# A change to a kernel

A Trainium2 kernel in raw Bass. Each change is traced through the code before it is run; then its result is given, and at the end why.

## The inputs

The reference program's inputs, by name, type and shape:

~~~text
x: float32 [64, 64, 256]
ctx_2048: float32 [64, 64, 256]
L0_attn_Wq: float32 [256, 2048]
L0_attn_Wk: float32 [256, 2048]
L0_attn_Wv: float32 [256, 2048]
L0_attn_Wb: float32 [256, 16]
L0_attn_bb: float32 [16]
L0_attn_Wg: float32 [256, 2048]
L0_attn_Wo: float32 [2048, 256]
L0_attn_qconv_w: float32 [2048, 4]
L0_attn_qconv_b: float32 [2048]
L0_attn_kconv_w: float32 [2048, 4]
L0_attn_kconv_b: float32 [2048]
L0_attn_qn_w: float32 [128]
L0_attn_qn_b: float32 [128]
L0_attn_kn_w: float32 [128]
L0_attn_kn_b: float32 [128]
L0_xattn_w: float32 [256]
L0_xattn_u: float32 [256]
L0_ffn_router_weight: float32 [8, 256]
L0_ffn_router_bias: float32 [8]
L0_ffn_gate_up_proj: float32 [8, 256, 512]
L0_ffn_gate_up_proj_bias: float32 [8, 512]
L0_ffn_down_proj: float32 [8, 256, 256]
L0_ffn_down_proj_bias: float32 [8, 256]
L1_attn_wq: float32 [256, 256]
L1_attn_wk: float32 [256, 64]
L1_attn_wv: float32 [256, 64]
L1_attn_wo: float32 [256, 256]
L1_attn_sink: float32 [1, 16, 1, 1]
L1_xattn_Wq: float32 [256, 256]
L1_xattn_bq: float32 [256]
L1_xattn_Wk: float32 [256, 256]
L1_xattn_bk: float32 [256]
L1_xattn_Wv: float32 [256, 256]
L1_xattn_bv: float32 [256]
L1_xattn_Wo: float32 [256, 256]
L1_xattn_bo: float32 [256]
L1_ffn_ln1_w: float32 [256]
L1_ffn_ln2_w: float32 [256]
L1_ffn_Wq: float32 [256, 256]
L1_ffn_Wk: float32 [256, 256]
L1_ffn_Wv: float32 [256, 256]
L1_ffn_Wo: float32 [256, 256]
L1_ffn_A: float32 [256, 16]
L1_ffn_B: float32 [16, 1024]
L1_ffn_W_in_base: float32 [1024, 256]
L1_ffn_W_up_base: float32 [1024, 256]
L1_ffn_W_down: float32 [256, 1024]
~~~

## The kernel

This version passes the check below. Parts that the changes do not touch are left out, as marked.

~~~python
from contextlib import ExitStack
import concourse.bass as bass
from concourse import mybir
F32 = mybir.dt.float32
BF16 = mybir.dt.bfloat16
F32R = mybir.dt.float32r
ALU = mybir.AluOpType
ACT = mybir.ActivationFunctionType
P = 128
SEQ = 64
SEQS = 64
D = 256
DC = D // P
TOK = SEQS * SEQ
TILES = TOK // P
BT = 4
BLK = BT * P
# ... lines 18 to 20 left out
KW = 4
# ... lines 22 to 40 left out
        before = isinstance(self.n, int) and self.n + d < 0
# ... lines 42 to 59 left out
def linear_attention(nc, new_sem, x_sb, ident, x_in, w_qk, w_v, w_g, w_o, w_taps, w_beta, b_beta, ln_cols, qk_parts, g_parts, o_parts, v_parts, decays):
# ... lines 61 to 63 left out
    with ExitStack() as ctx:
        def sb(name, shape, dt=F32):
            return ctx.enter_context(nc.sbuf_tensor("a_" + name, shape, dt))
        def two(name, shape, dt=F32):
            return [sb(f"{name}{i}", shape, dt) for i in range(2)]
        def psum(name, shape, dt=F32):
            return ctx.enter_context(nc.psum_tensor("a_" + name, shape, dt))
# ... lines 71 to 78 left out
        neghalf, diag = sb("neghalf", [P, 2 * BT]), sb("diag", [P, BT, SEQ])
# ... lines 80 to 85 left out
        hst, hm = two("hst", [P, 2 * BT, 6]), two("hm", [P, 5, 2 * BT])
# ... lines 87 to 90 left out
        dr, dm, em, at = (two(n, [P, BT, SEQ]) for n in ("dr", "dm", "em", "at"))
# ... lines 92 to 94 left out
        X, Y = psum("X", [P, 2, BLK]), psum("Y", [P, BT, D])
# ... lines 96 to 304 left out
        def _(pe):
# ... lines 306 to 382 left out
            def scores(a):
# ... lines 384 to 386 left out
                for i in range(BT):
                    for s in range(2):
                        part = slice((2 * i + s) * SEQ, (2 * i + s + 1) * SEQ)
# ... lines 390 to 457 left out
        def _(act):
# ... lines 459 to 489 left out
            def front(a, i):
# ... lines 491 to 495 left out
                nc.scalar.activation(c[i][p][:], PB[i][:], ACT.Identity, bias=taps[p][:, bias:bias + 1],
                                     scale=taps[p][:, tap + KW - 1:tap + KW]).then_inc(s_tap0, 1)
# ... lines 498 to 501 left out
            def normalise(a, i):
                m, q = a.index(1), a.q
                act.wait_ge(s_hnb, m + 1)
                for j in range(BT):
                    k = i * BT + j
                    nc.scalar.activation(nrm[i][q][:, j, :], TB[i][:, j, :], ACT.Identity, bias=hnb[q][:, k:k + 1],
                                         scale=hrs[q][:, k:k + 1]).then_inc(s_norm, 1)
            def leave(a, i):
                m, q = a.index(1), a.q
                act.wait_ge(s_bck, m * 2 + 1 + i)
                nc.scalar.activation(hat[i][q][:], PB[i][:], ACT.Identity, bias=lncol[:, 2 * i + 1:2 * i + 2],
                                     scale=lncol[:, 2 * i:2 * i + 1]).then_inc(s_hat, 1)
# ... lines 514 to 567 left out
        def _(dve):
# ... lines 569 to 604 left out
            def conv(a, i):
                m, p = a.index(2), a.p
                tap = (TAPQ, TAPK)[i]
                for k in range(KW - 2, -1, -1):
# ... lines 609 to 615 left out
                    nc.vector.scalar_tensor_tensor(out=acc, in0=src, scalar=taps[p][:, tap + k:tap + k + 1], in1=acc,
                                                   op0=ALU.mult, op1=ALU.add).then_inc(s_conv, 1)
# ... lines 618 to 621 left out
            def variance(m, p):
# ... lines 623 to 625 left out
                nc.vector.tensor_tensor(out=df, in0=me, in1=mo, op=ALU.subtract).then_inc(s_hmath, 1)
                nc.vector.scalar_tensor_tensor(out=m2, in0=Me, scalar=P * LN_EPS, in1=Mo, op0=ALU.add, op1=ALU.add).then_inc(s_hmath, 1)
# ... lines 628 to 630 left out
                nc.vector.scalar_tensor_tensor(out=hve[p][:], in0=m2, scalar=1.0 / P, in1=d2, op0=ALU.mult, op1=ALU.add).then_inc(s_hvar, 1)
# ... lines 632 to 639 left out
            def residual(blk, done):
                dve.wait_ge(s_y, done)
                for i in range(2):
                    xs = x_sb[:, bass.ds(blk * BT + 2 * i, 2), :]
                    nc.vector.tensor_tensor(out=xs, in0=Y[:, 2 * i:2 * i + 2, :], in1=xs, op=ALU.add).then_inc(s_yout, 1)
            def step(a):
# ... lines 646 to 660 left out
                if a.has(1):
                    dve.wait_ge(s_dm, a.index(2))
                    dve.wait_ge(dr_in[q], (a.pair(1) + 1) * 32)
                    nc.vector.tensor_tensor_scan(out=flat(em[q]), data0=flat(dr[q]), data1=flat(dm[q]), initial=0.0, op0=ALU.mult,
                                                 op1=ALU.add).then_inc(s_em, 1)
# ... lines 666 to 674 left out
def recurrence_and_experts(nc, new_sem, x_sb, ident, slots, wts, rows, outs, bias_rows, gu_parts, w_gu, w_down, b_experts, w_router, b_router,
                           ctx_in, wu_cols, w_kv, b_cross, kvd):
    E = 8
# ... lines 678 to 683 left out
    NS = DC * BLK // SEQ
    I2 = 2 * D
    with ExitStack() as ctx:
        def sb(name, shape, dt=F32):
            return ctx.enter_context(nc.sbuf_tensor("m_" + name, shape, dt))
        def some(n, name, shape, dt=F32):
            return [sb(f"{name}{i}", shape, dt) for i in range(n)]
        def psum(name, shape, dt=F32):
# ... lines 692 to 699 stand in the diff
        rw, rb, wuc, wc = sb("rw", [P, DC, E]), sb("rb", [P, E]), sb("wuc", [P, 2 * DC]), sb("wc", [P, 3, DC])
        neghalf, iota, start_at = sb("neghalf", [P, BT]), sb("iota", [P, E]), sb("start_at", [P, E])
        before, every = sb("before", [P, P], BF16), sb("every", [P, P], BF16)
        st, mv = some(2, "st", [P, BT, 6]), some(2, "mv", [P, BT, 2])
        ve, ng, rs, nm = (some(2, n, [P, BT]) for n in ("ve", "ng", "rs", "nm"))
        lg, mx8, ix8 = sb("lg", [P, BT, E]), sb("mx8", [P, BT, E]), sb("ix8", [P, BT, E], mybir.dt.uint32)
        ixf, te = sb("ixf", [P, TILES, 2]), sb("te", [P, 3, BT])
        sent_to, row_of = sb("sent_to", [P, TILES, 2], mybir.dt.uint32), sb("row_of", [P, TILES, 2])
        moved = sb("moved", [P, E])
        oh, picked = sb("oh", [P, 2, BT, E]), sb("picked", [P, 2, BT, E])
        both = sb("both", [P, BT, E], BF16)
        base, rank = some(2, "base", [P, E]), sb("rank", [P, BT, E])
# ... lines 712 to 718 left out
        def S(name):
            if name not in sems:
                sems[name] = new_sem("m_" + name)
            return sems[name]
        xh = some(2, "xh", [P, BT, D])
        with ExitStack() as rounds:
            def own(name, shape, dt=F32):
                return rounds.enter_context(nc.sbuf_tensor("m_" + name, shape, dt))
# ... lines 727 to 733 left out
        with ExitStack() as tiles:
            def own(name, shape, dt=F32):
                return tiles.enter_context(nc.sbuf_tensor("m_" + name, shape, dt))
# ... lines 737 to 747 left out
            HT, GA, UP = ([bank[:, k, :].rearrange("p (c n) -> p c n", c=DC) for k in range(2)] for bank in (TV, TK, TF))
# ... lines 749 to 756 left out
            def _(sp):
                sp.dma_start(wuc[:], wu_cols).then_inc(S("w_in"), 16)
                sp.dma_start(ctx_t[0][:], ctx_in[0:BLK, :].rearrange("(j p) d -> p j d", p=P)).then_inc(S("ctx_in"), 16)
                for dst, src in ((rw[:], w_router), (rb[:], b_router)):
                    sp.dma_start(dst, src).then_inc(S("w_in"), 16)
                sp.dma_start(b_in[:], b_cross).then_inc(S("b_in"), 16)
                sp.dma_start(wkv[:], w_kv).then_inc(S("kv_w"), 16)
                sp.dma_start(ctx_t[1][:], ctx_in[BLK:2 * BLK, :].rearrange("(j p) d -> p j d", p=P)).then_inc(S("ctx_in1"), 16)
                sp.wait_ge(S("b_split"), 5)
                for q in range(3):
                    sp.dma_start(bias_rows[q, :].rearrange("(p c) -> p c", p=P), b_piece[q][:]).then_inc(S("b_out"), 16)
                sp.wait_ge(S("b_out"), 16 * 3)
                sp.dma_start(bkv[:], bias_rows[:, 0:2 * D]).then_inc(S("kv_w"), 16)
# ... lines 770 to 780 left out
                sp.wait_ge(S("const"), 14)
                sp.dma_start(rows[E * ROOM:E * ROOM + ROWS, :].rearrange("(h p) d -> p h d", p=P),
                             zeros[:].unsqueeze(1).to_broadcast([P, 2, D])).then_inc(S("filled"), 16)
# ... lines 784 to 1082 left out
            def _(act):
# ... lines 1084 to 1088 left out
                def normalise(k, b, out, done):
                    act.wait_ge(S(f"nm{k}"), b + 1)
                    for j in range(BT):
                        nc.scalar.activation(out[:, j, :], x_sb[:, b * BT + j, :], ACT.Identity, bias=nm[k][:, j:j + 1],
                                             scale=rs[k][:, j:j + 1]).then_inc(S(done), 1)
# ... lines 1094 to 1190 left out
            def _(dve):
# ... lines 1192 to 1254 left out
                    nc.vector.tensor_tensor(out=both[:], in0=oh[:, 0], in1=oh[:, 1], op=ALU.add).then_inc(S("both"), 1)
# ... lines 1256 to 1361 left out
                def rows_low(i):
                    dve.wait_ge(S("x_hTe"), i + 1)
                    nc.vector.tensor_tensor(out=hT[i % 2][:, 1], in0=HT[i % 2], in1=hT[i % 2][:, 0].bitcast(F32),
                                            op=ALU.subtract).then_inc(S("x_hTl"), 1)
# ... lines 1366 to 1385 left out
                def result(i):
# ... lines 1387 to 1389 left out
                    nc.vector.scalar_tensor_tensor(out=ys[i % STORES][:], in0=bias_of[i % 4][:, 0:D].unsqueeze(1).to_broadcast([P, 2, D]),
                                                   scalar=2.0, in1=YB[i % 2], op0=ALU.mult, op1=ALU.add).then_inc(S("x_y"), 1)
# ... lines 1392 to 1401 left out
def layer_one(nc, new_sem, x_sb, ident, slots, wts, outs, kvd, bias_rows, a):
    H, HD = 16, 16
    G8 = P // HD
    SC = float(HD) ** -0.5
    F_ = 1024
    FT = F_ // P
    R = 16
# ... lines 1409 to 1411 left out
    KV = 4
    HQ = 4
    QKD = (H + KV) * HD
    AX = mybir.AxisListType.X
    FIRST = dict(G=-2, Dn=-1, D=0, Dt=1, En=1, E=2, Et=3, F=4, Ft=5, M=7, Md=8)
    with ExitStack() as ctx:
        def sb(name, shape, dt=F32):
            return ctx.enter_context(nc.sbuf_tensor("l_" + name, shape, dt))
        def psum(name, shape, dt=F32):
            return ctx.enter_context(nc.psum_tensor("l_" + name, shape, dt))
        counters = {}
        def S(name):
            if name not in counters:
# ... lines 1425 to 1431 stand in the diff
        fa, fb, lnw = sb("fa", [P, DC, R]), sb("fb", [R, F_]), sb("lnw", [P, 2 * DC])
        win, wup = (sb(n, [P, 2, DC, F_], F32R) for n in ("win", "wup"))
        wdn = sb("wdn", [P, FT, D])
        fb3 = sb("fb3", [3 * 32, F_], F32R)
        headmask = sb("headmask", [P, HQ])
        woa = sb("woa", [P, DC, R])
        cmask = sb("cmask", [P, G8, SEQ], BF16)
        identb = sb("identb", [P, P], BF16)
# ... lines 1440 to 1446 stand in the diff
        ve, rs = {k: sb("ve" + k, [P, 2]) for k in "DEF"}, {k: sb("rs" + k, [P, 2]) for k in "DEF"}
        ng, nm = {k: sb("ng" + k, [P, 1]) for k in "DEF"}, {k: sb("nm" + k, [P, 2]) for k in "DEF"}
        one, more = sb("one", [P, 1]), sb("more", [P, 1])
# ... lines 1450 to 1459 stand in the diff
        eT = sb("eT", [P, H // 2, P])
        kv, q = [sb(f"kv{k}", [P, 2, D]) for k in range(3)], sb("q", [P, D])
        prod = sb("prod", [P, H, H, HD])
        sco, se = sb("sco", [P, H, H]), sb("se", [P, 3, H])
        att, attT = sb("att", [P, D]), sb("attT", [P, DC, P])
        modT, gmT = sb("modT", [R, P]), sb("gmT", [R, P])
        gm3 = [sb(f"gm3{k}", [3 * 32, 2 * P], F32R) for k in range(2)]
# ... lines 1467 to 1470 left out
        SS = psum("SS", [P, 2, BLK])
        P0, P1, GA, UA, MI, EB = (psum(n, [P, BLK]) for n in ("P0", "P1", "GA", "UA", "MI", "EB"))
        block = ctx.enter_context(nc.Block())
        def tile(t):
            return bass.ds(t, 1)
        def started(n):
            return not isinstance(n, int) or n > 0
        def wait_if(eng, sem, n):
            if started(n):
                eng.wait_ge(sem, n)
        def cap(n):
            return min(n, TILES) if isinstance(n, int) else n
# ... lines 1483 to 1488 left out
        KX = HQ
        USES = {
            "EB": [("d_xT", "D", [("D_xT", 1, 1)]), ("d_av", "Dt", [("D_o", 1, 1)]), ("e_q", "E", [("E_q", 1, 1)]),
                   ("d_oT", "Dt", [("D_oT", 1, 1)]), ("d_wo", "Dt", [("D_x", 1, 1)]), ("d_v", "D", [("D_vb", 4, 4)]),
# ... lines 1493 to 1499 stand in the diff
            "GA": [("m_0", "M", [("M_silu", 2, 1)]), ("m_1", "M", [("M_silu", 2, 2)]), ("m_down", "Md", [("M_x", 1, 1)])],
            "UA": [("m_0", "M", [("M_hid", 2, 1)]), ("m_1", "M", [("M_hid", 2, 2)])],
        }
        WEIGHTS, D_WEIGHTS = 9, 6
# ... lines 1504 to 1511 stand in the diff
            sp.dma_start(raw_up, a["wup"]).then_inc(S("raw_in"), 16)
            for tensor, name in ((ewq, "ewq"), (ewo, "ewo"), (fwqk, "fwqk"), (fwv, "fwv"), (fb, "fb"), (lnw, "lnw"), (wdn, "wdn")):
                sp.dma_start(tensor[:], a[name]).then_inc(S("w_in"), 16)
            at = 2 * D
            for tensor in (ebq3, ebo3):
                sp.dma_start(tensor[:], bias_rows[:, at:at + D]).then_inc(S("w_in"), 16)
                at += D
            def load_kv(t):
                if t >= 3:
                    sp.wait_ge(S("E_pav"), H * (t - 2))
                sp.dma_start(kv[t % 3][:].rearrange("p k d -> p (k d)"), kvd[t * P:(t + 1) * P, :]).then_inc(S(f"kv_in{t % 3}"), 16)
            def store(t):
                sp.wait_ge(S("M_x"), t + 1)
                sp.dma_start(a["out"][bass.ds(t * P, P), :], x_sb[:, tile(t), :]).then_inc(S("stored"), 16)
# ... lines 1526 to 1528 left out
        def _(pool):
            nc.gpsimd.memset(cmask[:], 0.0).then_inc(S("masked"), 1)
            nc.gpsimd.memset(neghalf[:], -0.5).then_inc(S("masked"), 1)
# ... lines 1532 to 1536 left out
            def power(k, n):
                def piece(t):
                    pool.wait_ge(S(k + "_ve"), n * t + n)
                    nc.gpsimd.tensor_tensor(out=rs[k][:, 0:n], in0=ve[k][:, 0:n], in1=neghalf[:, 0:n], op=ALU.pow).then_inc(S(k + "_rs"), 1)
                return piece
            def products_qk(t):
# ... lines 1543 to 1545 left out
                qv = q[:].rearrange("p (h d) -> p h d", d=HD)
                kk = kv[t % 3][:, 0, :].rearrange("p (g d) -> p g d", d=HD)
                for h in range(H):
                    nc.gpsimd.tensor_tensor(out=prod[:, h], in0=qv[:, h:h + 1, :].to_broadcast([P, H, HD]), in1=kk,
                                            op=ALU.mult).then_inc(S("E_pqk"), 1)
            def products_av(t):
                pool.wait_ge(S("E_w"), t + 1)
                vv = kv[t % 3][:, 1, :].rearrange("p (d g) -> p d g", d=HD)
                for h in range(H):
# ... lines 1555 to 1573 stand in the diff
                uses = USES[bank]
                k = [u[0] for u in uses].index(use)
                i = t + FIRST[uses[k][1]]
                for back in range(1, 2 * len(uses) + 1):
# ... lines 1578 to 1580 left out
                    if not isinstance(before, int) or 0 <= before < TILES:
                        for sem, per, n in left:
                            pe.wait_ge(S(sem), per * before + n)
# ... lines 1584 to 1595 left out
                    last = nc.tensor.transpose(bank[:, c * P:(c + 1) * P], src[:, c * P:(c + 1) * P], ident)
                return last
            def scores(k):
                for half in range(2):
# ... lines 1600 to 1613 stand in the diff
                    last = nc.tensor.transpose(SS[:, j // 4, (j % 4) * P:(j % 4 + 1) * P], ex[k][:, 2 * j:2 * j + 2, :], ident)
                return last
            def weighted_values(k, bank):
                for j in range(H // 2):
# ... lines 1618 to 1625 left out
            def d_qk(t):
                pe.wait_ge(S("D_xT"), t + 1)
                free("P0", "d_qk", t)
                product(P0[:, 0:QKD], lambda c: xT["D"][:, c, :], lambda c: dwqk[:, c, :]).then_inc(S("D_pj"), 1)
            def d_qkT(t):
                pe.wait_ge(S("D_qk"), 2 * t + 2)
# ... lines 1632 to 1635 left out
            def d_v(t):
                free("EB", "d_v", t)
                product(EB[:, 0:64], lambda c: xT["D"][:, c, :], lambda c: dwv[:, c, :]).then_inc(S("D_pv"), 1)
            def d_s(t):
                pe.wait_ge(S("D_q"), t + 1)
                pe.wait_ge(S("D_kx"), KX * (t + 1))
# ... lines 1642 to 1656 left out
            def d_wo(t):
                pe.wait_ge(S("D_oT"), t + 1)
                free("EB", "d_wo", t)
                product(EB[:, 0:D], lambda c: oT["D"][:, c, :], lambda c: dwo[:, c, :]).then_inc(S("D_wo"), 1)
# ... lines 1661 to 1678 left out
            def f_zT(t):
                pe.wait_ge(S("F_xn"), t + 1)
                free("MI", "f_zT", t)
                turn(MI, xn["F"]).then_inc(S("F_zTp"), 1)
            def f_qk(t):
# ... lines 1684 to 1688 left out
            def f_v(t):
                free("P1", "f_v", t)
                product(P1[:, 0:D], lambda c: xT["F"][:, c, :], lambda c: fwv[:, c, :]).then_inc(S("F_pv"), 1)
            def f_s(t):
                pe.wait_ge(S("F_qk"), t + 1)
                pe.wait_ge(S("F_kx"), KX * (t + 1))
                free("SS", "f_s", t)
                scores("F").then_inc(S("F_s"), 1)
            def ft_eT(t):
                pe.wait_ge(S("F_exp"), t + 1)
                free("SS", "ft_eT", t)
                weights_T("F").then_inc(S("F_eTp"), 1)
            def ft_av(t):
# ... lines 1702 to 1704 left out
                weighted_values("F", MI).then_inc(S("F_av"), 1)
            def ft_oT(t):
                pe.wait_ge(S("F_o"), t + 1)
                free("MI", "ft_oT", t)
                turn(MI, o["F"]).then_inc(S("F_oTp"), 1)
            def ft_a(t):
# ... lines 1711 to 1714 left out
                product(MI[0:R, P:2 * P], lambda c: fa[:, c, :], lambda c: x2f[t % 2][:, c, :]).then_inc(S("F_ap"), 1)
            PASSES = [(c, i, j) for c in range(DC) for i, j in ((0, 0), (0, 1), (1, 0))]
            def m_half(half):
                def piece(t):
                    pair, part = divmod(t, 2)
                    if t == 0:
                        pe.wait_ge(S("w_low"), 3)
                    pe.wait_ge(S("F_gm3"), 3 * (2 * pair + 2))
                    pe.wait_ge(S("F_x2lo"), 2 * pair + 2)
                    for name, w, bank, done in (("GA", win, GA, "M_g"), ("UA", wup, UA, "M_u")):
                        free(name, f"m_{half}", t)
                        for k in range(2):
# ... lines 1727 to 1732 left out
                            if name == "GA":
                                last = nc.tensor.matmul(out, fb3[:, units], gm3[pair % 2][:], start=False, stop=True)
                        last.then_inc(S(done), 1)
                return piece
            def m_down(t):
                pe.wait_ge(S("M_hid"), 4 * (t // 2) + 4)
                free("GA", "m_down", t)
                for k in range(FT):
# ... lines 1741 to 1747 stand in the diff
                last = product(MI[:, m * R:(m + 1) * R], lambda c: fwo[:, c, m * P:(m + 1) * P], lambda c: fa[:, c, :])
            last.then_inc(S("woa_p"), 1)
            pe.wait_ge(S("woa"), 1)
            iterate(pe, [("M", m_half(0)), ("D", d_xT), ("E", e_xT), ("Dt", d_eT), ("D", d_qk), ("Dt", d_av), ("Ft", ft_eT), ("E", e_q),
                         ("F", f_zT), ("M", m_half(1)), ("Ft", ft_av), ("Dt", d_oT), ("D", d_qkT), ("Dt", d_wo), ("F", f_qk),
                         ("Ft", ft_oT), ("D", d_v), ("F", f_v), ("Ft", ft_a), ("D", d_s), ("Md", m_down), ("Et", et_aT), ("Et", et_wo),
                         ("F", f_s)])
        @block.scalar
        def _(act):
# ... lines 1757 to 1762 left out
            def normalise(k):
                n = 2 if k == "F" else 1
                def piece(t):
                    act.wait_ge(S(k + "_ng"), t + 1)
                    act.wait_ge(S(k + "_rs"), t + 1)
                    nc.scalar.activation(nm[k][:, 0:n], rs[k][:, 0:n], ACT.Identity, scale=ng[k][:]).then_inc(S(k + "_nm"), 1)
                    wait_if(act, S("F_zTp" if k == "F" else k + "_xTp"), t)
                    act.wait_ge(S(k + "_nm"), t + 1)
                    nc.scalar.activation(xn[k][:], x_sb[:, t, :], ACT.Identity, bias=nm[k][:, n - 1:n], scale=rs[k][:, n - 1:n]).then_inc(S(k + "_xn"), 1)
                return piece
            def f_residual(t):
                act.wait_ge(S("F_rs"), t + 1)
                nc.scalar.activation(more[:], rs["F"][:, 0:1], ACT.Identity, bias=one[:]).then_inc(S("F_more"), 1)
# ... lines 1776 to 1778 left out
                nc.scalar.activation(x_sb[:, t, :], x_sb[:, t, :], ACT.Identity, bias=nm["F"][:, 0:1], scale=more[:]).then_inc(S("F_res"), 1)
            def e_q(t):
                wait_if(act, S("E_pqk"), H * t)
                act.wait_ge(S("E_qp"), t + 1)
                nc.scalar.activation(q[:], EB[:, 0:D], ACT.Copy).then_inc(S("E_q"), 1)
# ... lines 1784 to 1790 stand in the diff
                    wait_if(act, S(k + "_av"), t)
                    wait_if(act, S(other + "_av"), cap(t + ahead))
                    act.wait_ge(S(k + "_eTp"), t + 1)
                    nc.scalar.activation(eT[:], SS[:].rearrange("p b (j n) -> p (b j) n", n=P), ACT.Copy).then_inc(S(k + "_eT"), 1)
                return piece
            def f_x1(t):
# ... lines 1797 to 1801 left out
                for c in range(DC):
                    nc.scalar.activation(xT["F"][:, c, :], MI[:, c * P:(c + 1) * P], ACT.Identity, scale=lnw[:, c:c + 1]).then_inc(S("F_x1"), 1)
            def f_x2(t):
# ... lines 1805 to 1808 left out
                for c in range(DC):
                    nc.scalar.activation(x2f[t % 2][:, c, :], MI[:, c * P:(c + 1) * P], ACT.Identity,
                                         scale=lnw[:, DC + c:DC + c + 1]).then_inc(S("F_x2"), 1)
# ... lines 1812 to 1822 left out
            def spread_keys(k, bank, filled):
                def piece(t):
# ... lines 1825 to 1827 left out
                    for h in range(HQ):
                        nc.scalar.activation(kx[k][:, :, :, h, :].rearrange("p c s n -> p (c s) n"), keys, ACT.Identity,
                                             scale=headmask[:, h:h + 1]).then_inc(S(k + "_kx"), 1)
# ... lines 1831 to 1847 left out
            def ft_mod(t):
                wait_if(act, S("F_gm"), t)
                act.wait_ge(S("F_ap"), t + 1)
                nc.scalar.activation(modT[:], MI[0:R, 0:P], ACT.Tanh).then_inc(S("F_mod"), 1)
            def ft_gm_hi(t):
# ... lines 1853 to 1855 left out
                for k in range(2):
                    nc.scalar.activation(gm3[t // 2 % 2][32 * k:32 * k + R, t % 2 * P:(t % 2 + 1) * P], gmT[:], ACT.Copy).then_inc(S("F_gm3"), 1)
            def m_tanh(half):
                def piece(t):
                    pair, part = divmod(t, 2)
# ... lines 1861 to 1864 left out
                    act.wait_ge(S("M_g"), 2 * t + half + 1)
                    unit = 4 * part + 2 * half
                    nc.scalar.activation(hid[pair % 2][:, unit:unit + 2, :], GA[:].rearrange("p (k n) -> p k n", k=2), ACT.Tanh,
                                         scale=0.5).then_inc(S("M_th"), 1)
                return piece
            def et_exp(t):
                act.wait_ge(S("E_sub"), t + 1)
                nc.scalar.activation(sco[:], sco[:], ACT.Exp).then_inc(S("E_exp"), 1)
            def split_high(t):
# ... lines 1874 to 1877 left out
                    nc.scalar.activation(w[:, 0], r, ACT.Copy).then_inc(S("w_high"), 1)
                act.wait_ge(S("w_in"), 16 * WEIGHTS)
                for k in range(2):
                    nc.scalar.activation(fb3[64 * k:64 * k + R, :], fb[:], ACT.Copy).then_inc(S("w_high"), 1)
# ... lines 1882 to 1888 stand in the diff
                          ("F", normalise("F")), ("F", f_x2), ("F", f_x1), ("Ft", weights_T("F", "D", 5)), ("E", e_q), ("F", f_x2hi),
                          ("M", m_tanh(1)), ("Dt", leave(oT["D"], EB, "D_oTp", "D_wo", "D_oT")), ("D", spread_keys("D", P1, "D_qkTp")),
                          ("D", queries("D", P1, "D_qkTp", "D_q")), ("Ft", leave(oT["F"], MI, "F_oTp", "F_ap", "F_oT")),
                          ("F", f_residual), ("F", spread_keys("F", P0, "F_pj")), ("Ft", ft_mod), ("D", d_vb), ("Ft", ft_gm_hi),
                          ("En", normalise("E")), ("Et", leave(attT, EB, "E_aTp", "E_wo", "E_aT")),
                          ("F", queries("F", P0, "F_pj", "F_qk")), ("Dn", normalise("D")), ("F", f_vb), ("Et", split_high),
                          ("D", exponentials("D"))])
        @block.vector
        def _(dve):
            def row(t):
                return x_sb[:, tile(t), :].rearrange("p t d -> p (t d)")
            def combine(t):
                for k in range(2):
                    dve.wait_ge(S(f"G_in{k}"), 16 * t + 16)
                    if k:
                        dve.wait_ge(S("G_x"), 2 * t + 1)
                    nc.vector.scalar_tensor_tensor(out=row(t), in0=got[k][:], scalar=wts[:, tile(t), k:k + 1].rearrange("p t k -> p (t k)"),
                                                   in1=row(t), op0=ALU.mult, op1=ALU.add).then_inc(S("G_x"), 1)
            def statistics(k, before, per):
                def piece(t):
# ... lines 1909 to 1911 left out
                    if before:
                        dve.wait_ge(S(before), per * t + per)
# ... lines 1914 to 1919 left out
                    nc.vector.tensor_scalar(ve[k][:, 0:1], mv[k][:, 1:2], LN_EPS, None, ALU.add).then_inc(S(k + "_ve"), 1)
                    nc.vector.tensor_scalar(ng[k][:], mv[k][:, 0:1], -1.0, None, ALU.mult).then_inc(S(k + "_ng"), 1)
                    if k == "F":
                        nc.vector.tensor_scalar(ve[k][:, 1:2], mv[k][:, 1:2], 1.0 + RMS_EPS, RMS_EPS * LN_EPS, ALU.mult,
                                                ALU.add).then_inc(S(k + "_ve"), 1)
                return piece
            def d_rope(t):
# ... lines 1927 to 1937 stand in the diff
                nc.vector.tensor_tensor(out=qkt[:, H:2 * H, :].rearrange("p (v r) d -> p v r d", v=KV), in0=next(each_kv), in1=next(each_kv),
                                        op=ALU.add).then_inc(S("D_qk"), 1)
            def arguments(k):
                def piece(t):
# ... lines 1942 to 1960 stand in the diff
                    av = bank[:, 0:H * AV].rearrange("p (h a) -> p h a", a=AV)
                    wait_if(dve, S(k + "_o"), t)
                    dve.wait_ge(S(k + "_av"), t + 1)
                    nc.vector.reciprocal(rec[k][:], av[:, :, HD]).then_inc(S(k + "_rec"), 1)
                    wait_if(dve, S(k + "_oTp"), t)
                    dve.wait_ge(S(k + "_rec"), t + 1)
                    nc.vector.tensor_tensor(out=o[k][:].rearrange("p (h d) -> p h d", d=HD), in0=av[:, :, 0:HD],
                                            in1=rec[k][:].unsqueeze(2).to_broadcast([P, H, HD]), op=ALU.mult).then_inc(S(k + "_o"), 1)
                return piece
            def d_x(t):
                dve.wait_ge(S("D_wo"), t + 1)
                nc.vector.tensor_tensor(out=row(t), in0=EB[:, 0:D], in1=row(t), op=ALU.add).then_inc(S("D_x"), 1)
            def et_scores(k):
                def piece(t):
                    wait_if(dve, S("E_pav"), H * t)
                    dve.wait_ge(S("E_pqk"), H * t + 4 * k + 4)
                    nc.vector.reduce_sum(sco[:, 4 * k:4 * k + 4, :], prod[:, 4 * k:4 * k + 4], axis=AX).then_inc(S("E_sc"), 1)
                return piece
            def et_shift(t):
                dve.wait_ge(S("E_sc"), 4 * t + 4)
                nc.vector.reduce_max(se[:, 0, :], sco[:], axis=AX).then_inc(S("E_max"), 1)
                dve.wait_ge(S("E_max"), t + 1)
                nc.vector.tensor_tensor(out=sco[:], in0=sco[:], in1=se[:, 0, :].unsqueeze(2).to_broadcast([P, H, H]),
                                        op=ALU.subtract).then_inc(S("E_sub"), 1)
            def et_weights(t):
                dve.wait_ge(S("E_exp"), t + 1)
                nc.vector.reduce_sum(se[:, 1, :], sco[:], axis=AX).then_inc(S("E_sum"), 1)
# ... lines 1988 to 1992 left out
            def et_values(k):
                def piece(t):
                    wait_if(dve, S("E_aTp"), t)
                    dve.wait_ge(S("E_pav"), H * t + 4 * k + 4)
                    nc.vector.reduce_sum(att[:].rearrange("p (h d) -> p h d", d=HD)[:, 4 * k:4 * k + 4, :], prod[:, 4 * k:4 * k + 4],
                                         axis=AX).then_inc(S("E_att"), 1)
                return piece
            def et_x(t):
                dve.wait_ge(S("E_wo"), t + 1)
                nc.vector.tensor_tensor(out=row(t), in0=EB[:, 0:D], in1=row(t), op=ALU.add).then_inc(S("E_x"), 1)
            def ft_gm(t):
                wait_if(dve, S("F_gm3"), 3 * t)
# ... lines 2005 to 2014 stand in the diff
                nc.vector.tensor_tensor(out=part[:, 1], in0=x2f[t % 2][:], in1=part[:, 0].bitcast(F32), op=ALU.subtract).then_inc(S("F_x2lo"), 1)
            def split_low(t):
                if t:
                    return
                for k, (w, r) in enumerate(((win, raw_in), (wup, raw_up))):
                    dve.wait_ge(S("w_high"), k + 1)
                    nc.vector.tensor_tensor(out=w[:, 1], in0=r, in1=w[:, 0].bitcast(F32), op=ALU.subtract).then_inc(S("w_low"), 1)
                dve.wait_ge(S("w_high"), 4)
                nc.vector.tensor_tensor(out=fb3[32:32 + R, :], in0=fb[:], in1=fb3[0:R, :].bitcast(F32), op=ALU.subtract).then_inc(S("w_low"), 1)
            def m_hidden(half):
                def piece(t):
                    pair, unit = t // 2, 4 * (t % 2) + 2 * half
                    part = hid[pair % 2][:, unit:unit + 2, :].rearrange("p k n -> p (k n)")
                    dve.wait_ge(S("M_th"), 2 * t + half + 1)
                    nc.vector.scalar_tensor_tensor(out=part, in0=part, scalar=1.0, in1=GA[:], op0=ALU.add, op1=ALU.mult).then_inc(S("M_silu"), 1)
                    dve.wait_ge(S("M_u"), 2 * t + half + 1)
                    dve.wait_ge(S("M_silu"), 2 * t + half + 1)
                    nc.vector.tensor_tensor(out=part, in0=part, in1=UA[:], op=ALU.mult).then_inc(S("M_hid"), 1)
                return piece
            def m_x(t):
                dve.wait_ge(S("F_res"), t + 1)
                dve.wait_ge(S("M_dn"), t + 1)
                nc.vector.scalar_tensor_tensor(out=row(t), in0=GA[:, 0:D], scalar=0.5, in1=row(t), op0=ALU.mult,
                                               op1=ALU.add).then_inc(S("M_x"), 1)
            dve.wait_ge(S("d_in"), 16 * D_WEIGHTS)
            nc.vector.tensor_copy(identb[:], ident).then_inc(S("const"), 1)
# ... lines 2041 to 2062 stand in the diff
        ident = ctx.enter_context(nc.sbuf_tensor("ident", [P, P], F32))
        held = []
        def new_sem(name):
            held.append(nc.alloc_semaphore(name=name))
# ... lines 2067 to 2071 left out
        parts = [nc.dram_tensor(n, (rows, P, cols), F32, kind="Internal").ap()
                 for n, rows, cols in (("qk_parts", H0, 4 * DC * P), ("g_parts", H0, 2 * DC * P), ("o_parts", H0, 2 * D),
                                       ("v_parts", H0 // 2, 4 * DC * P))]
        decays = nc.dram_tensor("decays", (BLOCKS * H0, 2, BT * SEQ), F32, kind="Internal").ap()
        linear_attention(nc, new_sem, x_sb, ident[:], x_in, a["w_qk"], a["w_v"], a["w_g"], a["w_o"], a["w_taps"], a["w_beta"], a["b_beta"],
                         a["ln_cols"], *parts, decays)
        clear_semaphores()
        slots = ctx.enter_context(nc.sbuf_tensor("slots", [P, TILES, 2], mybir.dt.uint32))
# ... lines 2080 to 2086 stand in the diff
                               a["w_router"], a["b_router"], a["ctx_in"], a["wu_cols"], a["w_kv"], a["b_cross"], kvd)
        clear_semaphores()
        layer_one(nc, new_sem, x_sb, ident[:], slots, wts, outs, kvd, bias_rows, dict(a, out=out))
def head_tiles(w):
    rows, cols = w.shape
    return w.reshape(rows // P, P, cols // P, P).transpose(2, 1, 0, 3).reshape(cols // P, P, rows)
def attention_0_layout(np, i):
    by_channel = lambda a: a.reshape(H0, P, -1)
    pairs = np.arange(H0 // 2 + 1) % (H0 // 2)
    return {
        "w_qk": np.concatenate([head_tiles(i["L0_attn_Wq"]), head_tiles(i["L0_attn_Wk"])], axis=2),
        "w_taps": np.concatenate([by_channel(i["L0_attn_qconv_w"]), by_channel(i["L0_attn_kconv_w"]), by_channel(i["L0_attn_qconv_b"]),
                                  by_channel(i["L0_attn_kconv_b"])], axis=2),
# ... lines 2100 to 2116 left out
def layer_one_layout(np, i):
    heads, hd, kv_heads = 16, 16, 4
    half = hd // 2
    rows = lambda w: w.reshape(w.shape[0] // P, P, w.shape[1]).transpose(1, 0, 2)
    everywhere = lambda v: np.broadcast_to(v.reshape(1, -1), (P, v.size))
    columns = lambda v: v.reshape(DC, P).T
    h, f, j = (v.reshape(-1) for v in np.meshgrid(np.arange(heads), np.arange(2), np.arange(half), indexing="ij"))
    halves = lambda w: w[:, (h * hd + 2 * j + f)[:w.shape[1]]]
    dwqk = np.concatenate([halves(i["L1_attn_wq"]), halves(i["L1_attn_wk"])], axis=1)
    rank = np.arange(heads).reshape(2, 2, 4).transpose(1, 0, 2).reshape(-1)
    channels = (rank[:, None] * hd + np.arange(hd)).reshape(-1)
    kv_channels = (np.arange(kv_heads).reshape(2, 2).T.reshape(-1, 1) * hd + np.arange(hd)).reshape(-1)
    inv = 1.0 / np.float32(10000.0) ** (np.arange(half, dtype=np.float32) / half)
    angle = np.arange(SEQ, dtype=np.float32)[:, None] * inv.astype(np.float32)[None, :]
    place = np.arange(P) % SEQ
    channel = np.arange(P)
    cos, sin = (g(angle).astype(np.float32)[place] for g in (np.cos, np.sin))
    def by_channel(w):
        return w.reshape(w.shape[:-1] + (16, 16)).swapaxes(-1, -2).reshape(w.shape)
# ... lines 2136 to 2145 stand in the diff
        "headmask": (channel[:, None] // hd % 4 == np.arange(4)[None, :]).astype(np.float32),
        "win": rows(i["L1_ffn_W_in_base"].T), "wup": rows(i["L1_ffn_W_up_base"].T), "wdn": rows(i["L1_ffn_W_down"].T),
    }
def kernel(**inputs):
# ... lines 2150 to 2153 left out
    laid = {"x_in": inputs["x"].reshape(TOK, D)}
# ... lines 2155 to 2167 left out
~~~

## The check

Each version is built for the chip and then run in the instruction-level simulator with its race detector on. The run must end, and the outputs must be finite and agree with the reference within bounds. A version can fail by a data race, a semaphore race, a deadlock, NaN or inf, wrong values, a read of memory that it has not written, or a refusal by the build. The simulator fills memory that was never written with NaN and refuses most reads of bytes that still belong to an earlier tile. The race detector takes semaphore waits and drains, with what follows from them, as order. Queue order serves between TensorE's matmuls and transposes, except in the row-tile case below; on another engine it does not order a compute instruction's write after an earlier compute instruction's read, whatever the distance. It also counts as data races, when nothing orders them, two engines on one PSUM bank and 32-partition quadrant, reads included; two matmuls from different row tiles of one tiling mode into one bank and quadrant; and two Pool instructions in which different Q7 cores both read or both write the same 16 partitions, the cores being counted from each operand's start partition. A wait on an engine's compute instruction covers its earlier compute instructions. Most reads of SBUF or PSUM bytes last written under another tensor's name are refused, padding included.

## Change 1, to the kernel above

~~~diff
--- before.py
+++ after.py
@@ -692,8 +692,8 @@
             return ctx.enter_context(nc.psum_tensor("m_" + name, shape, dt))
         raw_gu, wgu = some(2, "raw_gu", [P, DC, I2]), some(3, "wgu", [P, 2, DC, I2], F32R)
         wd_high, wd_low = sb("wd_high", [P, E, DC, D], F32R), sb("wd_low", [P, E, DC, D], F32R)
-        b_in, b_rest = sb("b_in", [P, 8]), sb("b_rest", [P, 8])
-        b_piece = some(3, "b_piece", [P, 8], BF16)
+        b_in, b_rest = sb("b_in", [P, 16]), sb("b_rest", [P, 16])
+        b_piece = some(3, "b_piece", [P, 16], BF16)
         wkv, bkv, kvs = sb("wkv", [P, DC, 2 * D]), sb("bkv", [3, 2 * D], BF16), some(2, "kvs", [P, 2 * D])
         NB = D + 2 * DC
         biases, bias_of, ones3 = sb("biases", [P, E, NB]), some(4, "bias_of", [P, NB]), sb("ones3", [3, P], BF16)
@@ -1425,7 +1425,8 @@
                 counters[name] = new_sem("l_" + name)
             return counters[name]
         dwqk, dwv, dwo = sb("dwqk", [P, DC, QKD]), sb("dwv", [P, DC, 64]), sb("dwo", [P, DC, D])
-        rope, sink = sb("rope", [P, 2, HD]), sb("sink", [P, H])
+        rope = sb("rope", [P, 2, HD])
+        sink3, inverse3 = sb("sink3", [3, 2, BLK], BF16), sb("inverse3", [3, P], BF16)
         ewq, ewo = sb("ewq", [P, DC, D]), sb("ewo", [P, DC, D])
         ebq3, ebo3, ones3 = sb("ebq3", [3, D], BF16), sb("ebo3", [3, D], BF16), sb("ones3", [3, P], BF16)
         fwqk, fwv, fwo = sb("fwqk", [P, DC, 4 * P]), sb("fwv", [P, DC, D]), sb("fwo", [P, DC, D])
@@ -1440,7 +1441,6 @@
         neghalf = sb("neghalf", [P, 2])
         xn = {k: sb("xn" + k, [P, D]) for k in "DEF"}
         got = [sb(f"got{k}", [P, D]) for k in range(2)]
-        of_tile, ready = sb("of_tile", [P, 2], mybir.dt.uint32), sb("ready", [P, 1])
         xT = {k: sb("xT" + k, [P, DC, P]) for k in "DF"}
         xTE = sb("xTE", [P, DC, P])
         st, mv = {k: sb("st" + k, [P, 6]) for k in "DEF"}, {k: sb("mv" + k, [P, 2]) for k in "DEF"}
@@ -1450,10 +1450,10 @@
         qk = {k: sb("qk" + k, [P, DC, P]) for k in "DF"}
         qkt = sb("qkt", [P, 2 * H, HD])
         vbd = {k: sb("vbd" + k, [P, 2, H // 2, 2, AV]) for k in "DF"}
-        hm = {k: sb("hm" + k, [P, 3, H]) for k in "DF"}
+        hm = {k: sb("hm" + k, [P, H]) for k in "DF"}
         rec = {k: sb("rec" + k, [P, H]) for k in "DF"}
         o, oT = {k: sb("o" + k, [P, D]) for k in "DF"}, {k: sb("oT" + k, [P, DC, P]) for k in "DF"}
-        rt, qr = sb("rt", [P, H + KV, HD]), sb("qr", [P, H + KV, HD])
+        rt = sb("rt", [P, H + KV, HD])
         mark = sb("mark", [P, 1])
         kx = {k: sb("kx" + k, [P, DC, 2, HQ, SEQ]) for k in "DF"}
         ex = {k: sb("ex" + k, [P, H, SEQ]) for k in "DF"}
@@ -1493,7 +1493,7 @@
                    ("et_aT", "Et", [("E_aT", 1, 1)]), ("et_wo", "Et", [("E_x", 1, 1)])],
             "SS": [("d_eT", "Dt", [("D_eT", 1, 1)]), ("ft_eT", "Ft", [("F_eT", 1, 1)]), ("d_s", "D", [("D_arg", 1, 1)]),
                    ("f_s", "F", [("F_arg", 1, 1)])],
-            "P0": [("d_qk", "D", [("D_rt", 2, 2)]), ("f_qk", "F", [("F_qk", 1, 1), ("F_kx", KX, KX)])],
+            "P0": [("d_qk", "D", [("D_qk", 2, 2)]), ("f_qk", "F", [("F_qk", 1, 1), ("F_kx", KX, KX)])],
             "P1": [("e_xT", "E", [("E_xT", 1, 1)]), ("d_qkT", "D", [("D_q", 1, 1), ("D_kx", KX, KX)]), ("f_v", "F", [("F_vb", 4, 4)])],
             "MI": [("f_zT", "F", [("F_x1", 2, 2), ("F_x2", 2, 2)]), ("ft_av", "Ft", [("F_o", 1, 1)]), ("ft_oT", "Ft", [("F_oT", 1, 1)]),
                    ("ft_a", "Ft", [("F_gm", 1, 1)])],
@@ -1504,8 +1504,9 @@
         CONSTS = 9
         @block.sync
         def _(sp):
-            for tensor, name in ((dwqk, "dwqk"), (rope, "rope"), (sink, "sink"), (headmask, "headmask"), (dwv, "dwv"), (dwo, "dwo")):
+            for tensor, name in ((dwqk, "dwqk"), (rope, "rope"), (headmask, "headmask"), (dwv, "dwv"), (dwo, "dwo")):
                 sp.dma_start(tensor[:], a[name]).then_inc(S("d_in"), 16)
+            sp.dma_start(sink3[:].rearrange("q b n -> q (b n)"), bias_rows[:, 4 * D:4 * D + H * SEQ]).then_inc(S("d_in"), 16)
             for tensor, name in ((fwo, "fwo"), (fa, "fa")):
                 sp.dma_start(tensor[:], a[name]).then_inc(S("wo_in"), 16)
             sp.dma_start(raw_in, a["win"]).then_inc(S("raw_in"), 16)
@@ -1555,19 +1556,17 @@
                     nc.gpsimd.tensor_tensor(out=prod[:, h], in0=sco[:, h:h + 1, :].to_broadcast([P, HD, H]), in1=vv,
                                             op=ALU.mult).then_inc(S("E_pav"), 1)
             def gather(t):
-                wait_if(pool, S("G_ready"), 2 * t)
                 wait_if(pool, S("G_x"), 2 * t)
-                nc.gpsimd.tensor_tensor(out=ready[:], in0=neghalf[:, 0:1], in1=neghalf[:, 0:1], op=ALU.mult).then_inc(S("G_ready"), 1)
-                nc.gpsimd.tensor_copy(of_tile[:], slots[:, tile(t), :].rearrange("p t k -> p (t k)")).then_inc(S("G_at"), 1)
-                pool.wait_ge(S("G_ready"), 2 * t + 1)
-                pool.wait_ge(S("G_at"), t + 1)
-                nc.gpsimd.tensor_tensor(out=ready[:], in0=neghalf[:, 0:1], in1=neghalf[:, 0:1], op=ALU.mult).then_inc(S("G_ready"), 1)
                 for k in range(2):
                     nc.gpsimd.indirect_dma_start(got[k][:], None, outs[:, :],
-                                                 bass.IndirectOffsetOnAxis(ap=of_tile[:, k:k + 1], axis=0)).then_inc(S(f"G_in{k}"), 16)
+                                                 bass.IndirectOffsetOnAxis(ap=slots[:, t, k:k + 1], axis=0)).then_inc(S(f"G_in{k}"), 16)
+            def ft_gm_lo(t):
+                pool.wait_ge(S("F_gm3"), 3 * t + 2)
+                part = gm3[t // 2 % 2][:, t % 2 * P:(t % 2 + 1) * P]
+                nc.gpsimd.tensor_tensor(out=part[64:64 + R, :], in0=gmT[:], in1=part[0:R, :].bitcast(F32), op=ALU.subtract).then_inc(S("F_gm3"), 1)
             pool.wait_ge(S("masked"), 4)
             iterate(pool, [("F", power("F", 2)), ("Et", products_av), ("Dn", power("D", 1)), ("En", power("E", 1)), ("E", products_qk),
-                           ("G", gather)])
+                           ("G", gather), ("Ft", ft_gm_lo)])
         @block.tensor
         def _(pe):
             def free(bank, use, t):
@@ -1600,14 +1599,14 @@
                     if k == "F":
                         nc.tensor.matmul(SS[:, half, :], identb[:], cmask[:], start=True, stop=False, skip_group_check=True)
                     else:
-                        nc.tensor.matmul(SS[:, half, 0:2], identb[:], identb[:, 0:2], start=True, stop=False, skip_group_check=True)
+                        nc.tensor.matmul(SS[:, half, :], inverse3[:], sink3[:, half, :], start=True, stop=False, skip_group_check=True)
                 for c in range(DC):
                     for half in range(2):
                         for s in range(2):
                             rows = slice(half * SEQ, (half + 1) * SEQ)
                             last = nc.tensor.matmul(SS[s * SEQ:(s + 1) * SEQ, half, c * HQ * SEQ:(c + 1) * HQ * SEQ],
                                                     qk[k][rows, c, s * SEQ:(s + 1) * SEQ], kx[k][rows, c, s],
-                                                    start=k == "D" and c == 0, stop=True, skip_group_check=True)
+                                                    start=False, stop=True, skip_group_check=True)
                 return last
             def weights_T(k):
                 for j in range(H // 2):
@@ -1741,7 +1740,7 @@
                     last = nc.tensor.matmul(GA[:, 0:D], hid[t // 2 % 2][:, k, t % 2 * P:(t % 2 + 1) * P], wdn[:, k, :], start=k == 0, stop=k == FT - 1)
                 last.then_inc(S("M_dn"), 1)
             pe.wait_ge(S("d_in"), 16 * D_WEIGHTS)
-            pe.wait_ge(S("const"), 12)
+            pe.wait_ge(S("const"), 13)
             pe.wait_ge(S("masked"), 4)
             pe.wait_ge(S("wo_in"), 32)
             for m in range(DC):
@@ -1784,7 +1783,7 @@
             def exponentials(k):
                 def piece(t):
                     act.wait_ge(S(k + "_arg"), t + 1)
-                    nc.scalar.activation(ex[k][:], ex[k][:], ACT.Exp).then_inc(S(k + "_exp"), 1)
+                    nc.scalar.activation(ex[k][:], ex[k][:], ACT.Exp, scale=SC).then_inc(S(k + "_exp"), 1)
                 return piece
             def weights_T(k, other, ahead):
                 def piece(t):
@@ -1882,7 +1881,7 @@
             act.wait_ge(S("d_in"), 16 * D_WEIGHTS)
             act.wait_ge(S("woa_p"), 1)
             nc.scalar.activation(woa[:], MI[:, 0:DC * R].rearrange("p (c r) -> p c r", c=DC), ACT.Copy).then_inc(S("woa"), 1)
-            act.wait_ge(S("const"), 12)
+            act.wait_ge(S("const"), 13)
             act.wait_ge(S("masked"), 4)
             iterate(act, [("M", m_tanh(0)), ("D", leave(xT["D"], EB, "D_xTp", "D_pv", "D_xT")), ("Dt", weights_T("D", "F", -4)),
                           ("Ft", exponentials("F")), ("E", leave(xTE, P1, "E_xTp", "E_qp", "E_xT")), ("Et", et_exp),
@@ -1927,11 +1926,12 @@
                 dve.wait_ge(S("D_pj"), t + 1)
                 wait_if(dve, S("D_qkTp"), t)
                 x = P0[:, 0:QKD].rearrange("p (h f j) -> p h f j", f=2, j=HD // 2)
+                qr = P0[:, 0:QKD].rearrange("p (h d) -> p h d", d=HD)
                 cos, sin = (rope[:, i, :].unsqueeze(1).to_broadcast([P, H + KV, HD]) for i in range(2))
-                nc.vector.tensor_tensor(out=qr[:], in0=P0[:, 0:QKD].rearrange("p (h d) -> p h d", d=HD), in1=cos,
-                                        op=ALU.mult).then_inc(S("D_rt"), 1)
                 nc.vector.tensor_tensor(out=rt[:].rearrange("p h (f j) -> p h f j", f=2), in0=x[:, :, ::-1, :],
                                         in1=sin.rearrange("p h (f j) -> p h f j", f=2), op=ALU.mult).then_inc(S("D_rt"), 1)
+                dve.wait_ge(S("D_rt"), 2 * t + 1)
+                nc.vector.tensor_tensor(out=qr, in0=qr, in1=cos, op=ALU.mult).then_inc(S("D_rt"), 1)
                 dve.wait_ge(S("D_rt"), 2 * t + 2)
                 nc.vector.tensor_tensor(out=qkt[:, 0:H, :], in0=qr[:, 0:H, :], in1=rt[:, 0:H, :], op=ALU.add).then_inc(S("D_qk"), 1)
                 each_kv = (v[:, H:H + KV, :].unsqueeze(2).to_broadcast([P, KV, H // KV, HD]) for v in (qr, rt))
@@ -1942,19 +1942,11 @@
                     ss = SS[:].rearrange("p b (h n) -> p (b h) n", n=SEQ)
                     wait_if(dve, S(k + "_arg"), t)
                     dve.wait_ge(S(k + "_s"), t + 1)
-                    nc.vector.reduce_max(hm[k][:, 0, :], ss, axis=AX).then_inc(S(k + "_max"), 1)
+                    nc.vector.reduce_max(hm[k][:], ss, axis=AX).then_inc(S(k + "_max"), 1)
+                    wait_if(dve, S(k + "_eTp"), t)
                     dve.wait_ge(S(k + "_max"), t + 1)
-                    if k == "D":
-                        nc.vector.scalar_tensor_tensor(out=hm[k][:, 1, :], in0=hm[k][:, 0, :], scalar=SC, in1=sink[:], op0=ALU.mult,
-                                                       op1=ALU.add).then_inc(S("D_top"), 1)
-                        dve.wait_ge(S("D_top"), t + 1)
-                        nc.vector.tensor_tensor(out=hm[k][:, 2, :], in0=sink[:], in1=hm[k][:, 1, :], op=ALU.subtract).then_inc(S("D_shift"), 1)
-                    else:
-                        nc.vector.tensor_scalar(hm[k][:, 2, :], hm[k][:, 0, :], -SC, None, ALU.mult).then_inc(S("F_shift"), 1)
-                    wait_if(dve, S(k + "_eTp"), t)
-                    dve.wait_ge(S(k + "_shift"), t + 1)
-                    nc.vector.scalar_tensor_tensor(out=ex[k][:], in0=ss, scalar=SC, in1=hm[k][:, 2, :].unsqueeze(2).to_broadcast([P, H, SEQ]),
-                                                   op0=ALU.mult, op1=ALU.add).then_inc(S(k + "_arg"), 1)
+                    nc.vector.tensor_tensor(out=ex[k][:], in0=ss, in1=hm[k][:].unsqueeze(2).to_broadcast([P, H, SEQ]),
+                                            op=ALU.subtract).then_inc(S(k + "_arg"), 1)
                 return piece
             def divide(k, bank):
                 def piece(t):
@@ -2005,10 +1997,6 @@
                 dve.wait_ge(S("F_mod"), t + 1)
                 nc.vector.scalar_tensor_tensor(out=gmT[:], in0=MI[0:R, P:2 * P], scalar=MOD_SCALE, in1=modT[:], op0=ALU.mult,
                                                op1=ALU.mult).then_inc(S("F_gm"), 1)
-            def ft_gm_lo(t):
-                dve.wait_ge(S("F_gm3"), 3 * t + 2)
-                part = gm3[t // 2 % 2][:, t % 2 * P:(t % 2 + 1) * P]
-                nc.vector.tensor_tensor(out=part[64:64 + R, :], in0=gmT[:], in1=part[0:R, :].bitcast(F32), op=ALU.subtract).then_inc(S("F_gm3"), 1)
             def f_x2lo(t):
                 dve.wait_ge(S("F_x2hi"), t + 1)
                 part = x2[t // 2 % 2][:, :, :, t % 2 * P:(t % 2 + 1) * P]
@@ -2041,22 +2029,23 @@
             for k in "DF":
                 nc.vector.memset(vbd[k][:], 0.0).then_inc(S("const"), 1)
             nc.vector.memset(ones3[:], 1.0).then_inc(S("const"), 1)
+            nc.vector.memset(inverse3[:], 1.0 / SC).then_inc(S("const"), 1)
             nc.vector.memset(one[:], 1.0).then_inc(S("const"), 1)
             for z in (fb3, *gm3):
                 nc.vector.memset(z[:].bitcast(F32), 0.0).then_inc(S("const"), 1)
-            dve.wait_ge(S("const"), 8)
+            dve.wait_ge(S("const"), 9)
             for k in "DF":
                 for h in range(2):
                     ones = vbd[k][h * SEQ:(h + 1) * SEQ, :, :, h, HD:AV]
                     nc.vector.memset(ones, 1.0).then_inc(S("const"), 1)
-            dve.wait_ge(S("const"), 12)
+            dve.wait_ge(S("const"), 13)
             dve.wait_ge(S("masked"), 4)
             iterate(dve, [("Et", et_scores(0)), ("Ft", arguments("F")), ("F", statistics("F", "E_x", 1)), ("Et", et_scores(2)),
                           ("Et", et_scores(1)), ("Et", et_scores(3)), ("Et", et_shift), ("Dt", divide("D", EB)), ("Et", et_weights),
                           ("M", m_hidden(0)), ("D", d_rope), ("Dn", combine), ("Et", et_values(0)), ("Ft", divide("F", MI)),
                           ("Dn", statistics("D", "G_x", 2)), ("F", f_x2lo), ("Dt", d_x), ("M", m_hidden(1)),
                           ("En", statistics("E", "D_x", 1)), ("Et", et_values(2)), ("Et", et_values(1)), ("Ft", ft_gm),
-                          ("Et", et_values(3)), ("D", arguments("D")), ("Ft", ft_gm_lo), ("Md", m_x), ("Et", et_x), ("Et", split_low)])
+                          ("Et", et_values(3)), ("D", arguments("D")), ("Md", m_x), ("Et", et_x), ("Et", split_low)])
 def decoder(nc, a, x_in, out):
     with ExitStack() as ctx:
         x_sb = ctx.enter_context(nc.sbuf_tensor("x_sb", [P, TILES, D], F32))
@@ -2080,7 +2069,7 @@
         wts = ctx.enter_context(nc.sbuf_tensor("wts", [P, TILES, 2], F32))
         rows = nc.dram_tensor("sorted_rows", (8 * (TOK + 2 * P) + 2 * P, D), F32, kind="Internal").ap()
         outs = nc.dram_tensor("sorted_outs", (EXPERT_TILES * 2 * P, D), F32, kind="Internal").ap()
-        bias_rows = nc.dram_tensor("bias_rows", (3, 4 * D), BF16, kind="Internal").ap()
+        bias_rows = nc.dram_tensor("bias_rows", (3, 4 * D + 16 * SEQ), BF16, kind="Internal").ap()
         gu_parts = nc.dram_tensor("gate_up_parts", (8, P, 4 * 2 * D), F32, kind="Internal").ap()
         kvd = nc.dram_tensor("context_kv", (TOK, 2 * D), F32, kind="Internal").ap()
         recurrence_and_experts(nc, new_sem, x_sb, ident[:], slots, wts, rows, outs, bias_rows, gu_parts, a["w_gu"], a["w_down"], a["b_experts"],
@@ -2136,10 +2125,10 @@
     return {
         "dwqk": rows(dwqk), "dwv": rows(i["L1_attn_wv"][:, kv_channels]), "dwo": rows(i["L1_attn_wo"][channels]),
         "rope": np.stack([np.concatenate([cos, cos], axis=1), np.concatenate([-sin, sin], axis=1)], axis=1),
-        "sink": everywhere(i["L1_attn_sink"].reshape(-1)[rank]),
         "ewq": rows(i["L1_xattn_Wq"].T), "ewo": rows(i["L1_xattn_Wo"].T),
         "w_kv": rows(np.concatenate([i["L1_xattn_Wk"].T, by_channel(i["L1_xattn_Wv"].T)], axis=1)),
-        "b_cross": np.concatenate([i["L1_xattn_bk"], by_channel(i["L1_xattn_bv"]), i["L1_xattn_bq"], i["L1_xattn_bo"]]).reshape(P, -1),
+        "b_cross": np.concatenate([i["L1_xattn_bk"], by_channel(i["L1_xattn_bv"]), i["L1_xattn_bq"], i["L1_xattn_bo"],
+                                   np.repeat(i["L1_attn_sink"].reshape(-1)[rank], SEQ)]).reshape(P, -1),
         "fwqk": rows(np.concatenate([i["L1_ffn_Wq"].T, i["L1_ffn_Wk"].T], axis=1)), "fwv": rows(i["L1_ffn_Wv"].T[:, channels]),
         "fwo": rows(i["L1_ffn_Wo"][:, channels]), "fa": rows(i["L1_ffn_A"]), "fb": i["L1_ffn_B"],
         "lnw": np.concatenate([columns(i["L1_ffn_ln1_w"]), columns(i["L1_ffn_ln2_w"])], axis=1),
~~~

### Trace

1. Hunks in order.
- 692: `b_in`, `b_rest`, `b_piece` widen from 8 to 16 columns.
- 1425: `sink` goes; `sink3` [3, 2, 512] and `inverse3` [3, 128], both bf16, arrive.
- 1441, 1450: `of_tile`, `ready`, `qr` go; `hm` becomes [P, H].
- 1493: bank `P0` is released after `d_qk` by `D_qk` instead of `D_rt`.
- 1504: `sink3` loads from `bias_rows` on `d_in`.
- 1556: `gather` reads offsets from `slots`, `G_ready` and `G_at` go; `ft_gm_lo` moves to Pool (`gm3`, `gmT`, `F_gm3`).
- 1599: D scores in `SS` are seeded by `inverse3` × `sink3`; score matmuls all use `start=False`.
- 1740, 1881, 2029: `const` counts 8→9 and 12→13, memset of `inverse3`.
- 1783, 1942: `SC` moves into the Exp; the sink shift leaves `arguments`.
- 1926: `d_rope` multiplies `P0` by cos in place.
- 1997: `ft_gm_lo` leaves VectorE.
- 2069, 2125: `bias_rows` becomes (3, 2048); `b_cross` gains the repeated sink.

2. Bias shapes. `b_cross` holds 4·256 + 16·64 = 2048 values, `reshape(P, -1)` gives [128, 16], matching `b_in`. Each `bias_rows[q, :]` as `(p c) -> p c` is [128, 16], matching `b_piece`. `sink3` reads columns 1024:2048, 1024 values = 2·512. The writer is the `b_out` store loop, whole rows, waited by `sp.wait_ge(S("b_out"), 16 * 3)` in the previous phase. The split instructions behind `b_split` are left out.

3. Counts. `d_in`: five tensors plus `sink3` = 6 DMAs, and `16 * D_WEIGHTS` = 96 holds. `const`: `identb` 1, `vbd` 2, `ones3`, `inverse3`, `one` 3, `fb3` and two `gm3` 3, total 9; four ones memsets bring 13. Both new constants agree. `CONSTS = 9` is unchanged; before the change the first stage was 8 and the last 12, so it equalled neither.

4. `SS` accumulation for D. The seed `matmul(SS[:, half, :], inverse3[:], sink3[:, half, :], start=True)` has K = 3, M = 128, N = 512: one bank, four quadrants, every column. The Trainium skill, PSUM — Partial Sum Buffer, states that a first matmul clears the bits of its bank and quadrants and sets them on the columns written, and that later ones add where the bit is set. So c = 0 and c = 1 (columns 0:256, 256:512) add onto the seed. Is the K = 3 seed a row-tile conflict with the K = 64 score matmuls? The check names row tiles of one tiling mode; the seed's tile is of another size. Half 0 (rows 0:64) and half 1 (rows 64:128) write separate banks. Operands start at partition 0 and are both bf16. `pe.wait_ge(S("d_in"), 96)` and `const` ≥ 13 cover both inputs.

5. Values. `SC` = 0.25, so `inverse3` = 4.0, exact in bf16. The seed is 4·(three pieces) = sink/SC. Old argument: SC·ss + sink − (SC·max + sink) = SC·(ss − max). New: Exp of SC·((ss + 4·sink) − (max + 4·sink)), the same up to rounding. Head index `(b h)` = 8·half + h meets the repeated `rank` order at 64 columns per head. F: SC·(ss − max) is the old −SC·max + SC·ss.

6. `arguments`. Removed waits: `D_top`, `k_shift`, which guarded only removed intermediates. `hm[k]` is rewritten by `reduce_max` after `wait_if(dve, S(k + "_arg"), t)`, which covers the previous subtract's read. `ex[k]` keeps `k_eTp`; `k_max` ≥ t+1 orders the read of `hm`. One PSUM input per instruction.

7. `d_rope`. t = 0: the `rt` product reads `P0`, `D_rt` = 1; the wait at 1 precedes the in-place cos product, `D_rt` = 2; the wait at 2 precedes two adds, `D_qk` = 2. t = 31: waits 63, 64. The PSUM write is fp32, one PSUM input each. `free("P0", ...)` now waits `D_qk` ≥ 2·before + 2, the last reader of `P0`. `rt` at t+1 is ordered through `D_pj` ← `free` ← `f_qk` ← `D_qk`, and `D_qkTp` ≥ t+1 follows `pe.wait_ge(S("D_qk"), 2 * t + 2)`.

8. `gather`. `wait_if(pool, S("G_x"), 2 * t)` stays and guards `got[k]` against `combine(t-1)`. `slots[:, t, k:k + 1]` is written in the previous phase under the name `slots`; `clear_semaphores` is left out. The dummy `ready` instructions ordered only the removed copy. Whether they also served the Q7 cores, the Trainium skill does not say.

9. `F_gm3` with Pool. t = 0: `ft_gm_hi` (its waits are left out) brings 2, Pool waits 2, brings 3; `ft_gm(1)` waits `F_gm3` ≥ 3 before rewriting `gmT`, so ScalarE's next two increments follow Pool's. t = 31: wait 95, end 96, and the PE's `3 * (2 * pair + 2)` = 96 at pair 15. Each threshold has one way to be met. Is there a cycle? With `FIRST`, Ft runs tile i − 5 at the end of Pool's iteration i; PE's `m_half(0)` at iteration i runs tile i − 7 and needs at most tile i − 6, from Pool's previous iteration. Pool's next `power("F")` needs VectorE's `statistics("F")`, which stands before anything needing it. No cycle appears.

10. `ft_gm_lo` as a Pool operand. It reads `gmT` and `gm3` partitions 0:16 and writes `gm3` 64:80, all SBUF. Counted from each start partition, core 0 reads 0:16 and core 0 writes 64:80. The output is float32r; whether Pool may write it, the Trainium skill does not say.

11. Its neighbours on Pool. Which other Pool instruction writes partitions 64:80? `products_qk` writes `prod[:, h]` from partition 0 over 128 partitions, so core 4 writes 64:80; so do `products_av` and `power` (`rs[k]`). The check counts two Pool instructions whose different cores both write the same 16 partitions as a race, and the Trainium skill, GPSIMD Engine Reference, warns that consecutive Pool instructions are no barrier between cores. Before: `products_qk` at iteration i is E tile i − 2, then `gather` (waits `G_x` only), then `ft_gm_lo(i − 5)` waiting `F_gm3`. Does that wait cover `E_pqk` of the same iteration? Waiters on `E_pqk` ≥ 16(t)+4k+4 are `et_scores` in VectorE's next iteration and `e_q` of the next tile; `ft_gm_hi` and `ft_gm` stand earlier. It does not. After: `power("F")` of iteration i+1 waits `F_ve` from `statistics("F")`, which waits `E_x`; `ft_gm(t+1)`'s wait on `F_gm3` comes later in that VectorE iteration. Unordered as well. First meeting: iteration 5, `products_qk(3)` against `ft_gm_lo(0)`. The removed `G_ready` waits, Pool waiting on its own instruction, were the only such barrier near this place.

12. Weighing. Steps 2 to 9 close. Step 11 gives an unordered pair of Pool writes to partitions 64:80 from cores 0 and 4, present on every schedule from iteration 5. A build refusal of Pool's float32r output would come earlier but rests on no printed line. The forecast is a data race at `ft_gm_lo(0)`.

Verdict before the run: it fails with a data race (chance of passing: 14 in 100).

### Result

The version failed with a data race.

~~~text
RaceCondition: Serialization hazard (Pool instruction with Q7 core 4 writing SBUF partitions 64-79 then Pool instruction with Q7 core 0 writing SBUF partitions 64-79): the earlier instruction is Pool instruction #1512 and engine Pool is only synchronized with Pool instructions through #1494 when the current instruction issues; two Q7 cores both reading, or both writing, the same 16 SBUF partitions at the same time can corrupt data and hang the Pool engine (seen on trn2 hardware). Make the Pool engine wait for the earlier instruction's completion before it issues the current one.
Earlier instruction:
I-19969 :  PL TensorTensor out=[dt.float32@l_prod_set+3840:[[4096, 128], [1, 256]]] in=[dt.float32@l_q_set+240:[[256, 128], [0, 16], [1, 16]], dt.float32@l_kv0_set:[[512, 128], [1, 256]]] op=AluOpType.mult  update:S[l_E_pqk]++1
Current instruction:
I-19978 :  PL TensorTensor wait:S[l_F_gm3]>=2 out=[dt.float32r@l_gm30_set+16384:[[256, 16], [1, 128]]] in=[dt.float32@l_gmT_set:[[128, 16], [1, 128]], dt.float32@l_gm30_set:[[256, 16], [1, 128]]] op=AluOpType.subtract  update:S[l_F_gm3]++1
~~~

## Trying a fix

Step 11 found it: #1512 is `products_qk`'s last product (`l_prod_set+3840`, core 4); the current write is `ft_gm_lo(0)` (core 0), Pool synchronized only through #1494. Pool must wait for its own earlier work before `ft_gm_lo`, tail included, and for `ft_gm_lo` afterwards.

~~~diff
--- before.py
+++ after.py
@@ -1562,7 +1562,11 @@
                                                  bass.IndirectOffsetOnAxis(ap=slots[:, t, k:k + 1], axis=0)).then_inc(S(f"G_in{k}"), 16)
             def ft_gm_lo(t):
+                pool.wait_ge(S("F_rs"), cap(t + 2))
+                pool.wait_ge(S("E_pav"), H * cap(t + 3))
+                pool.wait_ge(S("E_pqk"), H * cap(t + 4))
                 pool.wait_ge(S("F_gm3"), 3 * t + 2)
                 part = gm3[t // 2 % 2][:, t % 2 * P:(t % 2 + 1) * P]
                 nc.gpsimd.tensor_tensor(out=part[64:64 + R, :], in0=gmT[:], in1=part[0:R, :].bitcast(F32), op=ALU.subtract).then_inc(S("F_gm3"), 1)
+                pool.wait_ge(S("F_gm3"), 3 * t + 3)
             pool.wait_ge(S("masked"), 4)
             iterate(pool, [("F", power("F", 2)), ("Et", products_av), ("Dn", power("D", 1)), ("En", power("E", 1)), ("E", products_qk),
~~~

Beside `ft_gm_lo(t)`, Pool has issued F tile t + 1, Et tile t + 2 and E tile t + 3, so the capped counts cover `power`, `products_av` and `products_qk`, at the tail too. The wait at 3t + 3 covers the following pair. All added counts come from increments already issued or due before the wait, so no cycle arises. Left-out waits of `ft_gm_hi`, and values not yet compared, are the remaining risk; passing is more likely than not. Chance of passing: 80 in 100.

The patched version passed the check.

The run confirms that the reported fault is gone, that the added waits do not deadlock, and that the check finds no other fault in the patched version; the patched version was not run on a chip. The patch cures the race and keeps the whole change. It gives up the overlap of `ft_gm_lo` with the Pool instructions on both sides. No run tested the capped tail waits or the closing wait alone.

## Why change 1 failed

The check counts the Q7 cores from the operand's start partition, so the 16 partitions 64:80 that `ft_gm_lo` writes belong to core 0, while the full-width `products_qk` writes them with core 4. No wait ordered the two: the wait on `F_gm3` does not cover the `products_qk` of the same iteration. The Trainium skill, GPSIMD Engine Reference, confirms that consecutive Pool instructions are no barrier between cores. Before the change the subtraction ran on VectorE, where no Q7 cores exist. The message reports possible corruption and a Pool hang, as seen on trn2. No chip run is shown.

The trace in hindsight. Step 11 decided it. One sentence in it is false: "The removed `G_ready` waits ... were the only such barrier". `pool.wait_ge(S("G_at"), t + 1)` was also Pool waiting on its own instruction. Step 8's sentence "The dummy `ready` instructions ordered only the removed copy" is false too: by the check a wait on an engine's compute instruction covers its earlier compute instructions, so the wait on `G_ready` ≥ 2t + 1 also ordered the `products_qk` of that iteration. Step 11's second pair, with the next `power("F")`, was never reported by a run; the patched version orders it with its last wait. Step 10's doubt is settled: Pool's float32r output built and ran. Step 8's doubt is settled for the check, since the patched version keeps the shortened `gather`. Steps 2, 8 and 9 rested on left-out lines (`b_split`, `clear_semaphores`, the waits of `ft_gm_hi`).

To carry over. When an instruction moves to Pool, work out for each operand, counting from its start partition, which Q7 core reads or writes each 16 partitions. Then look at the Pool instructions both before and after it. A semaphore wait or an explicit drain must order it against each one in which a different core reads the same 16 partitions that it reads or writes the same that it writes, and, whatever the core, against each one that writes bytes that it reads or writes, or reads bytes that it writes. Check this in the last iterations too, where some of those instructions no longer run.
